# A change to a kernel

A Trainium2 kernel in raw Bass. Each change is traced through the code before it is run; then its result is given, and at the end why.

## The inputs

The reference program's inputs, by name, type and shape:

~~~text
x: float32 [8, 128, 128]
cond_8: float32 [8, 8]
L0_cond_W_base: float32 [128, 128]
L0_cond_b_base: float32 [128]
L0_cond_As: float32 [8, 16, 128]
L0_cond_Bs: float32 [8, 128, 16]
L0_ffn_router_w: float32 [8, 128]
L0_ffn_w1: float32 [8, 512, 128]
L0_ffn_b1: float32 [8, 512]
L0_ffn_w2: float32 [8, 128, 512]
L0_ffn_b2: float32 [8, 128]
L1_cond_W_up: float32 [8, 256, 128]
L1_cond_b_up: float32 [8, 256]
L1_cond_W_gate: float32 [8, 256, 128]
L1_cond_b_gate: float32 [8, 256]
L1_cond_W_down: float32 [8, 128, 256]
L1_cond_b_down: float32 [8, 128]
L1_ffn_Wg: float32 [128, 8]
L1_ffn_W1: float32 [8, 128, 512]
L1_ffn_b1: float32 [8, 512]
L1_ffn_W2: float32 [8, 512, 128]
L1_ffn_b2: float32 [8, 128]
~~~

## The kernel

This version passes the check below. Parts that the changes do not touch are left out, as marked.

~~~python
from contextlib import ExitStack
import numpy as np
import concourse.bass as bass
from concourse import mybir
P = 128
T, C = 1024, 128
NC = T // P
E = 8
R = 16
F = 512
NF = F // P
FW = F + NF
H = 256
K = 2
LORA_SCALE = 32.0 / R
RING = 4
WB_RING = 4
NB = K * T // P
NPAIR = NB + E - 1
# ... lines 20 to 26 stand in the diff
NEG = -3.0e38
F32 = mybir.dt.float32
BF16 = mybir.dt.bfloat16
I32 = mybir.dt.int32
I16 = mybir.dt.int16
U32 = mybir.dt.uint32
ALU = mybir.AluOpType
ACT = mybir.ActivationFunctionType
AX = mybir.AxisListType
_WIDTHS = [("ident", P), ("tri", P), ("iota", P), ("rev", E), ("pcol", 1), ("lt", NC * E), ("le", E),
           ("slotj", NPAIR), ("dval", K * NC), ("cval", NC), ("same", P), ("coarse", 2), ("steps", STEPS)]
# ... lines 38 to 46 left out
WU, WG, WD, BU, BG, BD = 0, H, 2 * H, 3 * H, 3 * H + 2, 3 * H + 4
CW = 3 * H + 5
def constants():
# ... lines 50 to 54 left out
    put("ident", np.eye(P))
    put("tri", p[:, None] < p[None, :])
    put("iota", p[None, :])
    put("rev", E - np.arange(E)[None, :])
    put("pcol", p[:, None])
# ... lines 60 to 67 left out
    put("dval", (P * c + T * k).reshape(1, -1))
    put("cval", P * np.arange(NC)[None, :])
    put("same", p[:, None] // NJ == p[None, :] // NJ)
    put("coarse", (p[:, None] % NJ + 1 + NJ * np.arange(2)[None, :]) * DIGITS[0])
    put("steps", (p[:, None] % NJ + 1) * np.array(DIGITS)[None, :])
    return t
def adaln_moe(nc, xT, x, first, second, rows, w1, w2, cond_w, gate_w, v1, c1, v2, consts, out):
    with ExitStack() as ctx:
        def sb(name, shape, dt=F32):
            return ctx.enter_context(nc.sbuf_tensor(name, shape, dt))
        def sem(name):
            return ctx.enter_context(nc.semaphore(name))
# ... lines 80 to 86 stand in the diff
        first_sb = sb("first_sb", [P, FIRST])
        bT_sb = first_sb[:, BO:BO + E * R]
        rt_sb = first_sb[:, RT:RT + E]
        cr_sb = first_sb[:, CR:CR + NC]
        wb_sb = first_sb[:, WB:WB + C]
        a_sb = first_sb[:, LA:LA + C]
        bb_sb = first_sb[:, BB:BB + 1]
        b_sb = sb("b_sb", [P, C])
        w1_sb = sb("w1_sb", [P, E * FW])
        w2_sb = sb("w2_sb", [P, E * NF * C])
# ... lines 97 to 99 left out
        v1_sb = sb("v1_sb", [P, E, F])
        c1_sb = sb("c1_sb", [P, E * NF])
        v2_sb = sb("v2_sb", [P, E, NF, C])
        c2b_sb = sb("c2b_sb", [P, E, C])
# ... lines 104 to 106 left out
        def const(name):
            a, b = _AT[name]
            return cst[:, a:b]
        tri = sb("tri", [P, P], BF16)
        iota = sb("iota", [P, P], BF16)
        ltle = sb("ltle", [P, NC * E + E], BF16)
        held = sb("held", [P, 1], BF16)
        ones = sb("ones", [P, P], BF16)
        same = sb("same", [P, P], BF16)
# ... lines 116 to 156 left out
        xs = sb("xs", [P, RING, C])
        w1_now = sb("w1_now", [P, WB_RING, FW])
        hT = sb("hT", [P, 2, F])
        y0 = sb("y0", [P, 3 * NC, C])
        yt = sb("yt", [P, 2, C])
        got = sb("got", [P, K, NC, C])
        xa = bsc[:].rearrange("p (c d) -> p c d", c=NC)
# ... lines 164 to 174 stand in the diff
        cexp = sb("cexp", [1, NC], I32)
        x1T = sb("x1T", [P, 2, P])
        su = sb("su", [P, 2, 2, P])
        hid = sb("hid", [P, 2, 2, P])
        dT = w_eff
        row = sb("row", [P, NC, ROW])
        sc = sb("sc", [P, NC, E])
        th = got[:, 0].rearrange("p c d -> p (c d)")
        scT = got[:, 1].rearrange("p c d -> p (c d)")
        reached = bsc[:].bitcast(BF16)[:, 0:T]
# ... lines 185 to 187 left out
        coarse_enough = sb("coarse_enough", [P, 2], BF16)
        enough = sb("enough", [P, 1], BF16)
        tau = sb("tau", [P, 1])
        thr = sb("thr", [P, 1])
        ahead = sb("ahead", [P, 1])
        gteq = sb("gteq", [P, 2, NC * E], BF16)
        pe_ = sb("pe_", [P, NC, E])
        pg_ = sb("pg_", [P, NC, E])
        past = sb("past", [P, NC, E])
        posi = sb("posi", [P, NC * E], I16)
# ... lines 198 to 200 left out
        hlf1h = sb("hlf1h", [P, NC * E, NH], BF16)
        hlfv = sb("hlfv", [P, NC, E, 2, NH], BF16)
        idx1 = sb("idx1", [P, E * NH], I32)
        xg = sb("xg", [P, E * NH, ROW])
        xsT = xg[:].rearrange("p i r -> p (i r)")[:, 0:NB * P]
        xgT = sb("xgT", [P, 2, CAP])
        h1T = sb("h1T", [P, 2, NF, CAP])
        yb = sb("yb", [P, 2, NH, C])
        Y1_RING = NC // NH
        y1 = x_sb[:].rearrange("p (r h) c -> p r h c", h=NH)
        in_first, in_xT, in_const, in_second, in_w1, in_w2, in_x, in_cw = (sem(n) for n in (
            "in_first", "in_xT", "in_const", "in_second", "in_w1", "in_w2", "in_x", "in_cw"))
        in_gw, in_v, in_crow, in_b2, in_c2b = sem("in_gw"), sem("in_v"), sem("in_crow"), sem("in_b2"), sem("in_c2b")
        dve = sem("dve_steps")
        consts_ready = sem("consts_ready")
        cexp_ready = sem("cexp_ready")
        cr2_ready, m1_ready, m1s_ready, g_ready, gmat_ready, logits = (sem(n) for n in (
            "cr2_ready", "m1_ready", "m1s_ready", "g_ready", "gmat_ready", "logits"))
        bsc_ready, w_summed, w_eff_ready, cols_ready = (sem(n) for n in (
            "bsc_ready", "w_summed", "w_eff_ready", "cols_ready"))
        hlf1h_ready, hlfv_ready = sem("hlf1h_ready"), [sem("hlfv_ready_0"), sem("hlfv_ready_1")]
        blk1h_ready, blkv_ready = sem("blk1h_ready"), [sem("blkv_ready_0"), sem("blkv_ready_1")]
        projected, c_tok_ready, rows0_written = sem("projected"), sem("c_tok_ready"), sem("rows0_written")
        mask_ready, prefix, onehots, slots = (sem(n) for n in ("mask_ready", "prefix", "onehots", "slots"))
        idx_ready, exi_ready, shift_ready, exp_ready = (sem(n) for n in (
            "idx_ready", "exi_ready", "shift_ready", "exp_ready"))
        held_in, held_ready, sidx_ready, pairm_ready, y0_cleared, yt_ready = (sem(n) for n in (
            "held_in", "held_ready", "sidx_ready", "pairm_ready", "y0_cleared", "yt_ready"))
        gathered = [sem(f"gathered_{q}") for q in range(RING)]
        x_turned, xsT_ready, w1_now_ready, h_ready, hT_ready, y_ready, y_kept, scattered, xa_ready = (
            sem(n) for n in ("x_turned", "xsT_ready", "w1_now_ready", "h_ready", "hT_ready",
                             "y_ready", "y_kept", "scattered", "xa_ready"))
        PIECES = [(0, 1), (1, 4), (4, NC)]
        got_in = [sem(f"got_in_{h}") for h in range(len(PIECES))]
        x1_ready, x1_turned, x1T_ready, upgate, silu_ready, hid_ready, down, dT_ready = (sem(n) for n in (
            "x1_ready", "x1_turned", "x1T_ready", "upgate", "silu_ready", "hid_ready", "down", "dT_ready"))
        d_turned, row_ready, logits1, tanh_ready, scT_ready, s_turned, sc_ready, rows1_written = (sem(n) for n in (
            "d_turned", "row_ready", "logits1", "tanh_ready", "scT_ready", "s_turned", "sc_ready", "rows1_written"))
        enough_ready, counted, tau_ready, tau_spread, gteq_ready, prefix1, onehot1, slots1, idx1_ready = (sem(n) for n in (
            "enough_ready", "counted", "tau_ready", "tau_spread", "gteq_ready", "prefix1", "onehot1", "slots1", "idx1_ready"))
        gathered1 = [sem(f"gathered1_{e}") for e in range(E)]
        added = [sem(f"added_{e}") for e in range(E)]
# ... lines 243 to 252 stand in the diff
            def load(dst, src, s):
                sp.dma_start(dst, src).then_inc(s, 16)
            load(first_sb[:], first, in_first)
            load(xT_sb[:], xT, in_xT)
            load(cst[:], consts, in_const)
            load(b_sb[:], second, in_second)
            load(crow_sb[:], rows[:, CNR:CNR + NC * E], in_crow)
            load(w1_sb[:], w1, in_w1)
            W2H = 6 * NF * C
            load(w2_sb[:, 0:W2H], w2[:, 0:W2H], in_w2)
# ... lines 263 to 266 left out
            load(w2_sb[:, W2H:], w2[:, W2H:], in_w2)
            load(b2_sb[:], rows[:, B2R:B2R + E * C].to_broadcast([P, E * C]), in_b2)
# ... lines 269 to 274 left out
            for e in range(E):
# ... lines 276 to 278 left out
                load(v1_sb[:, e], v1[:, e * F:(e + 1) * F], in_v)
                load(v2_sb[:, e].rearrange("p f c -> p (f c)"), v2[:, e * NF * C:(e + 1) * NF * C], in_v)
            load(x_sb[:], x.rearrange("(c p) d -> p c d", p=P), in_x)
            load(c2b_sb[:].rearrange("p e c -> p (e c)"), rows[:, C2R:C2R + E * C].to_broadcast([P, E * C]), in_c2b)
            sp.wait_ge(scattered, NB * 16)
            for h, (c0, c1_) in enumerate(PIECES):
# ... lines 285 to 296 stand in the diff
                sp.wait_ge(out_ready, g + 1)
                load(out.rearrange("(c p) d -> p c d", p=P)[:, 4 * g:4 * g + 4], x1[:, 4 * g:4 * g + 4], out_done)
            sp.wait_ge(out_done, 32)
        @block.gpsimd
        def _(pool):
            pool.wait_ge(idx_ready, 1)
# ... lines 303 to 310 left out
            def scatter(b):
                pool.wait_ge(y_kept, min(b + E, NPAIR))
                pool.indirect_dma_start(out=picked, out_offset=rows_at(sidx, b), in_=y0[:, b],
# ... lines 314 to 316 left out
                gather(b)
                if b == LAG:
                    pool.wait_ge(sidx_ready, 1)
                if b >= LAG:
                    scatter(b - LAG)
            for b in range(NB - LAG, NB):
# ... lines 323 to 330 stand in the diff
                    i = e * NH + h
                    pool.indirect_dma_start(out=xg[:, i], out_offset=None, in_=rows1,
                                            in_offset=rows_at(idx1, i)).then_inc(gathered1[e], 16)
            def add(e):
                for h in range(NH):
                    pool.wait_ge(y1_kept, NH * e + h + 1)
                    i = e * NH + h
                    pool.indirect_dma_start(out=plane[e], out_offset=rows_at(idx1, i), in_=y1[:, e % Y1_RING, h],
                                            in_offset=None).then_inc(added[e], 16)
            pool.wait_ge(hlf1h_ready, 1)
            pool.tensor_tensor(hlfv[:, :, :, 1], hlf1h[:].rearrange("p (c e) h -> p c e h", e=E),
                               const("cval").unsqueeze(2).unsqueeze(3).to_broadcast([P, NC, E, NH]), ALU.mult).then_inc(hlfv_ready[1], 1)
# ... lines 343 to 352 stand in the diff
            ident = const("ident")
            def keep_warm(out_bank, n):
                for _ in range(n):
                    pe.matmul(out_bank[:], ones[:], ones[:].unsqueeze(1).to_broadcast([P, 4, P]), start=True, stop=True)
            pe.wait_ge(consts_ready, 1)
            keep_warm(bank[7], 6)
            pe.wait_ge(in_first, 16)
            pe.matmul(bank[0][:, 0:E], bT_sb, rt_sb, start=True, stop=True).then_inc(m1_ready, 1)
            keep_warm(bank[7], 1)
            rt_all = rt_sb.unsqueeze(1).to_broadcast([P, NC, E])
# ... lines 363 to 365 left out
            pe.matmul(bank[1][:, NC * E:2 * NC * E], bb_sb.to_broadcast([P, P]), rt_all, start=True, stop=True).then_inc(g_ready, 1)
            keep_warm(bank[7], 3)
            pe.wait_ge(in_xT, 16)
            pe.wait_ge(gmat_ready, 1)
            for c in range(NC):
                mm = pe.matmul(bank[4][:, E * c:E * c + E], xT_sb[:, P * c:P * c + P], gmat[:, 0, c], start=True, stop=True)
            mm.then_inc(logits, 1)
            pe.wait_ge(in_const, 16)
            for g in range(2):
                pe.matmul(bank[2 + g][:], wb_sb, ident.unsqueeze(1).to_broadcast([P, 4, P]), start=True, stop=False)
# ... lines 376 to 378 left out
            def project(g):
                pe.wait_ge(w_eff_ready, g + 1)
                for c in range(4 * g, 4 * g + 4):
                    mm = pe.matmul(bank[5 + g][:, P * (c % 4):P * (c % 4) + P], xT_sb[:, P * c:P * c + P],
                                   w_eff[:, P * c:P * c + P], start=True, stop=True)
                mm.then_inc(projected, 1)
            def running_counts(out_ap, m, width, last=True):
                pe.matmul(out_ap[:, 0:NC * width], tri[:], m[:, 0:NC * width], start=True, stop=False)
                for d in range(1, NC):
                    pe.matmul(out_ap[:, d * width:NC * width], ones[:], m[:, 0:(NC - d) * width],
                              start=False, stop=last and d == NC - 1)
# ... lines 390 to 393 left out
            pe.matmul(bank[0][0:NC * E, 0:1], m0, ones[:, 0:1], start=True, stop=True).then_inc(held_in, 1)
# ... lines 395 to 405 left out
            for i in range(K * NC):
                mm = pe.matmul(bank[1][:, 0:2 * NB], slot1h[:, :, i], blkv[:, i].rearrange("p v b -> p (v b)"),
                               start=(i == 0), stop=(i == K * NC - 1))
            mm.then_inc(slots, 1)
            keep_warm(bank[3], 24)
            def turn_x(b):
# ... lines 412 to 414 left out
                pe.transpose(bank[b % 2][:, 0:P], xs[:, b % RING], ident).then_inc(x_turned, 1)
# ... lines 416 to 418 left out
            def up(j):
# ... lines 420 to 424 left out
                for f in range(NF):
                    mm = pe.matmul(bank[2 + j % 2][:, P * f:P * f + P], w1_now[:, j % WB_RING, P * f:P * f + P],
                                   xsT[:, bass.ds((j - e) * P, P)], start=True, stop=True)
                mm.then_inc(h_ready, 1)
            def down0(j):
# ... lines 430 to 433 left out
                for f in range(NF):
                    mm = pe.matmul(bank[6 + j % 2][:, 0:C], hT[:, j % 2, P * f:P * f + P],
                                   w2_sb[:, bass.ds(e * (NF * C) + f * C, C)], start=(f == 0), stop=(f == NF - 1))
                mm.then_inc(y_ready, 1)
# ... lines 438 to 452 left out
            def turn_x1(b):
# ... lines 454 to 456 left out
                pe.transpose(bank[0][:, 0:P], x1[:, b], ident).then_inc(x1_turned, 1)
            def up_gate(b):
# ... lines 459 to 461 left out
                for m in range(4):
                    mm = pe.matmul(bank[2 + b % 2][:, P * m:P * m + P], cw_sb[:, b, P * m:P * m + P], x1T[:, b % 2],
                                   start=True, stop=True)
                mm.then_inc(upgate, 1)
            def down1(b):
# ... lines 467 to 469 left out
                for h in range(2):
                    mm = pe.matmul(bank[4 + b % 2][:, 0:P], cw_sb[:, b, WD + P * h:WD + P * h + P],
                                   hid[:, b % 2, h], start=(h == 0), stop=(h == 1))
                mm.then_inc(down, 1)
            def turn_d(b):
                pe.wait_ge(dT_ready, b + 1)
                if b >= 1:
                    pe.wait_ge(row_ready, b)
                pe.transpose(bank[6][:, 0:P], dT[:, P * b:P * b + P], ident).then_inc(d_turned, 1)
                if b >= 2:
                    pe.wait_ge(tanh_ready, b - 1)
                pe.matmul(bank[(7, 1)[b % 2]][:, 0:P], gw_sb[:], dT[:, P * b:P * b + P],
                          start=True, stop=True).then_inc(logits1, 1)
            pe.wait_ge(in_gw, 32)
            for b in range(NC + 3):
                if b < NC:
                    turn_x1(b)
                if 0 <= b - 1 < NC:
                    up_gate(b - 1)
                if 0 <= b - 2 < NC:
# ... lines 490 to 520 stand in the diff
                                   hlfv[:, c, e].rearrange("p v h -> p (v h)"), start=(c == 0), stop=(c == NC - 1))
                mm.then_inc(slots1, 1)
            def turn_xg(e):
                pe.wait_ge(gathered1[e], 16 * NH)
                if e >= 1:
                    pe.wait_ge(xgT_ready, e)
# ... lines 527 to 590 stand in the diff
            act.wait_ge(cr2_ready, 1)
            for c in range(NC):
                act.activation(bsc[:, C * c:C * c + C], b_sb[:], ACT.Identity, scale=cr2[:, c:c + 1]).then_inc(bsc_ready, 1)
            act.wait_ge(in_const, 16)
            act.activation(cols0, const("iota").unsqueeze(2).to_broadcast([P, P, K * NC]), ACT.Copy).then_inc(cols_ready, 1)
            for g in range(2):
                act.wait_ge(w_summed, g + 1)
                act.activation(w_eff[:, 512 * g:512 * g + 512], bank[2 + g][:], ACT.Copy).then_inc(w_eff_ready, 1)
            for g in range(2):
                act.wait_ge(projected, g + 1)
                act.activation(c_tok[:, 4 * g:4 * g + 4].rearrange("p c d -> p (c d)"), bank[5 + g][:], ACT.Copy).then_inc(c_tok_ready, 1)
            act.wait_ge(blk1h_ready, 1)
            act.activation(blkv[:, :, 0], blk1h[:], ACT.Identity, scale=const("pcol")).then_inc(blkv_ready[0], 1)
# ... lines 604 to 607 left out
            act.activation(cols1, const("iota").unsqueeze(2).to_broadcast([P, P, K * NC]), ACT.Copy).then_inc(cols_ready, 1)
            def take_x(b):
                act.wait_ge(x_turned, b + 1)
                act.activation(xsT[:, P * b:P * b + P], bank[b % 2][:, 0:P], ACT.Identity, bias=bb_sb).then_inc(xsT_ready, 1)
            def take_h(j):
# ... lines 613 to 615 left out
                for f in range(NF):
                    ins = act.activation(hT[:, j % 2, P * f:P * f + P], bank[2 + j % 2][:, P * f:P * f + P], ACT.Relu,
                                         bias=w1_now[:, j % WB_RING, F + f:F + f + 1])
                ins.then_inc(hT_ready, 1)
# ... lines 620 to 625 left out
            for h, (c0, c1_) in enumerate(PIECES):
                act.dma_start(got[:, 1, c0:c1_], picked.rearrange("(k c p) d -> k p c d", p=P, k=K)[1, :, c0:c1_]).then_inc(got_in[h], 16)
            def take_x1(b):
# ... lines 629 to 631 left out
                act.activation(x1T[:, b % 2], bank[0][:, 0:P], ACT.Copy).then_inc(x1T_ready, 1)
            def silu(b):
# ... lines 634 to 636 left out
                for h in range(2):
                    ins = act.activation(su[:, b % 2, h], bank[2 + b % 2][:, P * h:P * h + P], ACT.Silu,
                                         bias=cw_sb[:, b, BU + h:BU + h + 1])
                ins.then_inc(silu_ready, 1)
            def take_d(b):
                act.wait_ge(down, b + 1)
                act.activation(dT[:, P * b:P * b + P], bank[4 + b % 2][:, 0:P], ACT.Identity,
                               bias=cw_sb[:, b, BD:BD + 1]).then_inc(dT_ready, 1)
            def take_row(b):
                act.wait_ge(d_turned, b + 1)
                act.activation(row[:, b, 0:C], bank[6][:, 0:P], ACT.Copy).then_inc(row_ready, 1)
            def squash(b):
                act.wait_ge(logits1, b + 1)
                act.activation(th[:, P * b:P * b + P], bank[(7, 1)[b % 2]][:, 0:P], ACT.Tanh, scale=0.5).then_inc(tanh_ready, 1)
# ... lines 651 to 657 left out
                if 0 <= b - 3 < NC:
                    take_row(b - 3)
                    squash(b - 3)
            for g in range(2):
                act.wait_ge(s_turned, g + 1)
                first_of_each = bank[2 + g][:].rearrange("p (c e j) -> p c e j", c=4, j=NJ)[:, :, :, 0]
# ... lines 664 to 697 stand in the diff
            def link(ins):
                done[0] = done[0] + 1
                ins.then_inc(dve, 1)
                v.wait_ge(dve, done[0])
            def bc(ap, dim, n):
                return ap.unsqueeze(dim).to_broadcast([*ap.shape[:dim], n, *ap.shape[dim:]])
            def int_sum(out_ap, in_ap):
                with nc.allow_low_precision(reason="integers, exact in float32"):
                    return v.tensor_reduce(out_ap, in_ap, AX.X, ALU.add)
            v.memset(ones[:], 1.0).then_inc(consts_ready, 1)
            v.wait_ge(in_first, 16)
            v.tensor_scalar(cr2[:], cr_sb, LORA_SCALE, None, ALU.mult).then_inc(cr2_ready, 1)
            v.wait_ge(cr2_ready, 1)
            v.wait_ge(m1_ready, 1)
            v.tensor_tensor(m1s[:], bc(bank[0][:, 0:E], 1, NC), bc(cr2[:], 2, E), ALU.mult).then_inc(m1s_ready, 1)
# ... lines 713 to 715 left out
            v.tensor_copy(tri[:], const("tri"))
            v.tensor_copy(same[:], const("same"))
            v.memset(tau[:], 0.0)
            v.tensor_copy(iota[:], const("iota"))
# ... lines 720 to 722 left out
            link(v.tensor_tensor(lg[:].rearrange("p c e -> p (c e)"), bank[4][:, 0:NC * E],
                                 gmat[:, 1].rearrange("p c e -> p (c e)"), ALU.add))
            for k in range(K):
                src = (lg, lg2)[k]
                link(v.tensor_reduce(top[:, k], src[:], AX.X, ALU.max))
                link(v.tensor_tensor(eq[:], src[:], bc(top[:, k], 2, E), ALU.is_equal))
# ... lines 729 to 733 left out
            v.tensor_tensor(mask[:], sel[:, 0], sel[:, 1], ALU.add).then_inc(mask_ready, 1)
# ... lines 735 to 737 left out
            v.tensor_tensor(shifted[:], lg[:], bc(top[:, 0], 2, E), ALU.subtract).then_inc(shift_ready, 1)
# ... lines 739 to 744 left out
            v.tensor_tensor(blk1h[:], bc(iota[:, 0:NB], 1, K * NC), bc(blk[:], 2, NB), ALU.is_equal).then_inc(blk1h_ready, 1)
            v.wait_ge(blk1h_ready, 1)
            v.tensor_tensor(blkv[:, :, 1], blk1h[:], bc(const("dval"), 2, NB), ALU.mult).then_inc(blkv_ready[1], 1)
            v.wait_ge(cols_ready, 1)
            v.tensor_tensor(slot1h[:], cols0, bc(loc[:], 1, P), ALU.is_equal).then_inc(onehots, 1)
# ... lines 750 to 752 left out
            link(v.tensor_tensor(passed[:], cb[:], const("iota")[:, 0:E], ALU.add))
            link(v.tensor_tensor(pairc[:], bc(passed[:], 1, NPAIR), bc(const("iota")[:, 0:NPAIR], 2, E), ALU.is_lt))
# ... lines 755 to 760 left out
            v.tensor_scalar(gidx[:], sidx[:], T - 1, None, ALU.bitwise_and).then_inc(idx_ready, 1)
# ... lines 762 to 764 left out
            def take_w1(j):
# ... lines 766 to 768 left out
                v.tensor_copy(w1_now[:, j % WB_RING], w1_sb[:, bass.ds(e * FW, FW)]).then_inc(w1_now_ready, 1)
# ... lines 770 to 775 left out
            v.memset(y0[:, 0:NB], 0.0).then_inc(y0_cleared, 1)
# ... lines 777 to 779 left out
            v.tensor_tensor(pairm[:], paire[:], pairx[:], ALU.is_equal).then_inc(pairm_ready, 1)
# ... lines 781 to 785 left out
            v.tensor_scalar(cexp[:], cmax[:], -1.0, float(E), ALU.mult, ALU.add).then_inc(cexp_ready, 1)
            def keep(j):
                e = expert[j]
                v.wait_ge(y_ready, j + 1)
                v.tensor_tensor(yt[:, j % 2], bank[6 + j % 2][:, 0:C], b2_sb[:, bass.ds(e * C, C)],
                                ALU.add).then_inc(yt_ready, 1)
# ... lines 792 to 795 left out
                v.scalar_tensor_tensor(at_b, yt[:, j % 2], pairm[:, j:j + 1], at_b, ALU.mult, ALU.add).then_inc(y_kept, 1)
# ... lines 797 to 813 left out
            def add_first(c):
# ... lines 815 to 817 left out
                v.scalar_tensor_tensor(xa[:, c], got[:, 0, c], wt[:, 0, c:c + 1], x_sb[:, c], ALU.mult, ALU.add).then_inc(xa_ready, 1)
            def add_second(c):
                v.wait_ge(xa_ready, c + 1)
                v.scalar_tensor_tensor(x1[:, c], got[:, 1, c], wt[:, 1, c:c + 1], xa[:, c], ALU.mult, ALU.add).then_inc(x1_ready, 1)
            def gate_up(b):
# ... lines 823 to 825 left out
                for h in range(2):
                    ins = v.scalar_tensor_tensor(hid[:, b % 2, h], bank[2 + b % 2][:, P * (2 + h):P * (3 + h)],
                                                 cw_sb[:, b, BG + h:BG + h + 1], su[:, b % 2, h], ALU.add, ALU.mult)
                ins.then_inc(hid_ready, 1)
            def score_batch(b):
                v.wait_ge(tanh_ready, b + 1)
                now = scT[:, P * b:P * b + P]
                v.tensor_scalar(now, th[:, P * b:P * b + P], 1.0, 0.5, ALU.add, ALU.mult).then_inc(scT_ready, 1)
                v.wait_ge(scT_ready, b + 1)
                for i in range(2):
                    v.tensor_scalar(reached[:, P * i:P * i + P], now, const("coarse")[:, i:i + 1], None, ALU.is_ge, ALU.add,
# ... lines 837 to 856 left out
            steps = const("steps")
            link(v.tensor_reduce(coarse_sum[:], coarse_n[:], AX.X, ALU.add))
            v.tensor_scalar(coarse_enough[:], coarse_sum[:], float(CAP), None, ALU.is_ge).then_inc(enough_ready, 1)
            v.wait_ge(cols_ready, 2)
            for s in range(STEPS):
                if s:
                    link(v.tensor_scalar(reached, scT, thr[:], None, ALU.is_ge, ALU.add, accum_out=count[:]))
                    v.tensor_scalar(enough[:], count[:], float(CAP), None, ALU.is_ge).then_inc(enough_ready, 1)
                early = s + 2 < STEPS
                if early:
# ... lines 867 to 874 stand in the diff
                    link(v.tensor_tensor(thr[:], tau[:], steps[:, s + 1:s + 2], ALU.add))
# ... lines 876 to 882 stand in the diff
            ins = v.tensor_tensor(at, sc[:], bc(tau_all, 1, NC), ALU.is_equal)
            ins.then_inc(gteq_ready, 1)
            v.wait_ge(gteq_ready, 1)
# ... lines 886 to 899 stand in the diff
                v.tensor_tensor(one1[:, e % 2], cols1[:, :, 0:NC], bc(loc1[:, e], 1, P),
                                ALU.is_equal).then_inc(onehot1, 1)
            def index(e):
# ... lines 903 to 946 stand in the diff
    import concourse.bacc as _bacc
    from concourse.bass_utils import run_bass_kernel_spmd as _run
    a = np.asarray
    table = constants()
    xf = a(x).reshape(T, C)
    parts = (P, E, F // P, C)
# ... lines 953 to 956 left out
        a(L1_cond_b_down).reshape(E, P, 1)], axis=2)
    laid_out = {
        "xT": xf.T,
        "x": xf,
        "first": np.concatenate([
            a(L0_cond_Bs).transpose(1, 0, 2).reshape(C, E * R), a(L0_ffn_router_w).T,
            np.repeat(a(cond_8).T, R, axis=0), a(L0_cond_W_base), a(L0_cond_As).reshape(E * R, C),
            a(L0_cond_b_base).reshape(C, 1)], axis=1),
        "second": a(L0_cond_Bs).transpose(0, 2, 1).reshape(E * R, C),
        "w1": np.concatenate([a(L0_ffn_w1).transpose(2, 0, 1), a(L0_ffn_b1).reshape(E, NF, P).transpose(2, 0, 1)],
# ... lines 967 to 969 left out
        "w2": a(L0_ffn_w2).transpose(2, 0, 1).reshape(NF, P, E, C).transpose(1, 2, 0, 3).reshape(P, E * NF * C),
        "cond_w": cond_w,
        "gate_w": np.repeat(a(L1_ffn_Wg), NJ, axis=1),
        "v1": a(L1_ffn_W1).transpose(1, 0, 2).reshape(C, E * F),
        "c1": a(L1_ffn_b1).reshape(E, NF, P).transpose(2, 0, 1).reshape(P, E * NF),
        "v2": a(L1_ffn_W2).reshape(E, NF, P, C).transpose(2, 0, 1, 3).reshape(P, E * NF * C),
# ... lines 976 to 988 left out
~~~

## The check

Each version is built for the chip and then run in the instruction-level simulator with its race detector on. The run must end, and the outputs must be finite and agree with the reference within bounds. A version can fail by a data race, a semaphore race, a deadlock, NaN or inf, wrong values, a read of memory that it has not written, or a refusal by the build. The simulator fills memory that was never written with NaN and refuses most reads of bytes that still belong to an earlier tile.

## Change 1, to the kernel above

~~~diff
--- before.py
+++ after.py
@@ -20,7 +20,8 @@
 CAP = 256
 NH = CAP // P
 ROW = C + E
-PLANES = 6
+SPARSE = 6
+DENSE = E - SPARSE
 NJ = P // E
 DIGITS = [2.0 ** -(5 + 4 * s) for s in range(6)]
 STEPS = len(DIGITS)
@@ -80,7 +81,7 @@
         rows0 = nc.dram_tensor("rows0", (T, C), F32).ap()
         rows1 = nc.dram_tensor("rows1", (T, ROW), F32).ap()
         picked = nc.dram_tensor("picked", (K * T, C), F32).ap()
-        plane = [nc.dram_tensor(f"plane{e}", (T, C), F32).ap() for e in range(PLANES)]
+        plane = [nc.dram_tensor(f"plane{e}", (T, C), F32).ap() for e in range(SPARSE)]
         bank = [ctx.enter_context(nc.psum_tensor(f"bank{i}", [P, 512], F32)) for i in range(8)]
         xT_sb = sb("xT_sb", [P, T])
         x_sb = sb("x_sb", [P, NC, C])
@@ -164,11 +165,9 @@
         cols0 = y0[:, 0:NC].rearrange("p c d -> p (c d)").bitcast(BF16).rearrange("p (s i) -> p s i", i=K * NC)
         cols1 = xT_sb[:].bitcast(BF16).rearrange("p (s i) -> p s i", i=K * NC)
         zero = y0[:, 0:NC].rearrange("p c d -> p (c d)")
-        iota_t = y0[:, NC:2 * NC].rearrange("p c d -> p (c d)")
-        spread1h = [w2_sb[:, 2 * T:3 * T], w2_sb[:, 3 * T:4 * T],
-                    y0[:, 2 * NC:3 * NC].rearrange("p c d -> p (c d)"), hT[:].rearrange("p r f -> p (r f)")]
-        idx1f = sb("idx1f", [P, (E - PLANES) * NH])
-        part = [(w1_sb, w2_sb)[e // 4][:, T * (e % 4):T * (e % 4) + T] for e in range(PLANES)]
+        yd = w2_sb[:, 2 * T:4 * T].rearrange("p (e c d) -> p e c d", e=DENSE, c=NC)
+        wd = sb("wd", [P, NC, DENSE])
+        part = [(w1_sb, w2_sb)[e // 4][:, T * (e % 4):T * (e % 4) + T] for e in range(SPARSE)]
         x1 = c_tok
         carg = sb("carg", [1, NC, E])
         cmax = sb("cmax", [1, NC])
@@ -243,10 +242,18 @@
         xg_turned, xgT_ready, h1_ready, h1T_ready, y1_ready, y1_kept, y1_sent = (sem(n) for n in (
             "xg_turned", "xgT_ready", "h1_ready", "h1T_ready", "y1_ready", "y1_kept", "y1_sent"))
         zero_ready, zeroed, out_ready, out_done = sem("zero_ready"), sem("zeroed"), sem("out_ready"), sem("out_done")
-        part_in = [sem(f"part_in_{e}") for e in range(PLANES)]
-        iota_ready, spread_ready, summed = sem("iota_ready"), sem("spread_ready"), sem("summed")
-        AHEAD = 4
+        part_in = [sem(f"part_in_{e}") for e in range(SPARSE)]
+        yd_kept = sem("yd_kept")
         GATHERS_AHEAD = 5
+        CHUNKS = T // CAP
+        HEAD = 6
+        UNITS = DENSE * CHUNKS + SPARSE
+        unit = [(True, SPARSE + d // CHUNKS, d % CHUNKS) for d in range(DENSE * CHUNKS)]
+        unit[HEAD:HEAD] = [(False, e, 0) for e in range(SPARSE)]
+        TAIL = range(HEAD + SPARSE, UNITS)
+        UP_BANKS = (4, 5, 2, 3)
+        def y_bank(n, h):
+            return 6 + n % 2 if n < HEAD else (6, 7, 1)[(NH * (n - HEAD) + h) % 3]
         block = ctx.enter_context(nc.Block())
         @block.sync
         def _(sp):
@@ -285,12 +292,12 @@
                 load(got[:, 0, c0:c1_], picked.rearrange("(k c p) d -> k p c d", p=P, k=K)[0, :, c0:c1_], got_in[h])
             sp.wait_ge(x1_ready, NC)
             sp.wait_ge(zero_ready, 1)
-            for e in range(PLANES):
+            for e in range(SPARSE):
                 load(plane[e].rearrange("(p r) d -> p (r d)", p=P), zero, zeroed)
             sp.wait_ge(row_ready, NC)
             sp.wait_ge(sc_ready, 2)
             load(rows1.rearrange("(c p) d -> p c d", p=P), row[:], rows1_written)
-            for e in range(PLANES):
+            for e in range(SPARSE):
                 sp.wait_ge(added[e], 16 * NH)
                 load(part[e].rearrange("p (c d) -> p c d", d=C), plane[e].rearrange("(c p) d -> p c d", p=P), part_in[e])
             for g in range(2):
@@ -323,8 +330,6 @@
                 scatter(b)
             pool.wait_ge(got_in[0], 32)
             pool.memset(zero, 0.0).then_inc(zero_ready, 1)
-            pool.iota(iota_t, [[1, T]], base=0, channel_multiplier=0,
-                      allow_small_or_imprecise_dtypes=True).then_inc(iota_ready, 1)
             def gather1(e):
                 pool.wait_ge(idx1_ready, e + 1)
                 for h in range(NH):
@@ -343,10 +348,10 @@
             pool.wait_ge(rows1_written, 16)
             for e in range(GATHERS_AHEAD):
                 gather1(e)
-            pool.wait_ge(zeroed, 16 * PLANES)
-            for e in range(PLANES):
+            pool.wait_ge(zeroed, 16 * SPARSE)
+            for e in range(SPARSE):
                 add(e)
-                if e + GATHERS_AHEAD < E:
+                if e + GATHERS_AHEAD < SPARSE:
                     gather1(e + GATHERS_AHEAD)
         @block.tensor
         def _(pe):
@@ -490,31 +495,38 @@
                     down1(b - 2)
                 if 0 <= b - 3 < NC:
                     turn_d(b - 3)
-            for c in range(NC):
-                pe.wait_ge(scT_ready, c + 1)
-                mm = pe.transpose(bank[2 + c // 4][:, P * (c % 4):P * (c % 4) + P], scT[:, P * c:P * c + P], ident)
-                if c % 4 == 3:
-                    mm.then_inc(s_turned, 1)
-            pe.wait_ge(enough_ready, 1)
-            for i in range(2):
-                mm = pe.matmul(bank[4][:, 0:1], same[:], coarse_enough[:, i:i + 1], start=(i == 0), stop=(i == 1))
-            mm.then_inc(counted, 1)
-            for s in range(1, STEPS):
+            def turn_scores(g):
+                for c in range(4 * g, 4 * g + 4):
+                    pe.wait_ge(scT_ready, c + 1)
+                    mm = pe.transpose(bank[2 + g][:, P * (c % 4):P * (c % 4) + P], scT[:, P * c:P * c + P], ident)
+                mm.then_inc(s_turned, 1)
+            def count_experts(s):
                 pe.wait_ge(enough_ready, s + 1)
-                pe.matmul(bank[4][:, 0:1], same[:], enough[:], start=True, stop=True).then_inc(counted, 1)
-            pe.wait_ge(tau_ready, 1)
-            pe.transpose(bank[5][:, 0:P], tau[:].to_broadcast([P, P]), ident).then_inc(tau_spread, 1)
-            pe.wait_ge(gteq_ready, 1)
-            running_counts(bank[2][:, 0:NC * E], gteq[:, 0], E)
-            for d in range(NC):
-                pe.matmul(bank[3][:, 0:NC * E], ones[:], gteq[:, 0, d * E:(d + 1) * E].unsqueeze(1).to_broadcast([P, NC, E]),
-                          start=(d == 0), stop=False)
-            for d in range(1, NC):
-                pe.matmul(bank[3][:, d * E:NC * E], ones[:], gteq[:, 1, 0:(NC - d) * E], start=False, stop=False)
-            pe.matmul(bank[3][:, 0:NC * E], tri[:], gteq[:, 1], start=False, stop=True).then_inc(prefix1, 1)
+                if s == 0:
+                    for i in range(2):
+                        mm = pe.matmul(bank[1][:, 0:1], same[:], coarse_enough[:, i:i + 1], start=(i == 0), stop=(i == 1))
+                else:
+                    mm = pe.matmul(bank[1][:, 0:1], same[:], enough[:], start=True, stop=True)
+                mm.then_inc(counted, 1)
+            def spread_tau():
+                pe.wait_ge(tau_ready, 1)
+                pe.transpose(bank[0][:, 0:P], tau[:].to_broadcast([P, P]), ident).then_inc(tau_spread, 1)
+            def count_ahead():
+                pe.wait_ge(gteq_ready, 1)
+                gt_out, at_out = bank[1][:, P:P + NC * E], bank[0][:, P:P + NC * E]
+                running_counts(gt_out, gteq[:, 0], E)
+                for d in range(NC):
+                    pe.matmul(at_out, ones[:], gteq[:, 0, d * E:(d + 1) * E].unsqueeze(1).to_broadcast([P, NC, E]),
+                              start=(d == 0), stop=False)
+                for d in range(1, NC):
+                    pe.matmul(at_out[:, d * E:NC * E], ones[:], gteq[:, 1, 0:(NC - d) * E], start=False, stop=False)
+                pe.matmul(at_out, tri[:], gteq[:, 1], start=False, stop=True).then_inc(prefix1, 1)
             def find_slots(e):
                 pe.wait_ge(onehot1, e + 1)
-                if e:
+                if e == 0:
+                    for hlfv_part in hlfv_ready:
+                        pe.wait_ge(hlfv_part, 1)
+                else:
                     pe.wait_ge(idx1_ready, e)
                 for c in range(NC):
                     mm = pe.matmul(bank[1][:, 0:2 * NH], one1[:, e % 2, :, c],
@@ -527,64 +539,91 @@
                 for h in range(NH):
                     mm = pe.transpose(bank[0][:, P * h:P * h + P], xg[:, e * NH + h, 0:C], ident)
                 mm.then_inc(xg_turned, 1)
-            def up1(e, h):
-                pe.wait_ge(xgT_ready, e + 1)
-                u = 2 * e + h
-                if u >= 3:
-                    pe.wait_ge(h1T_ready, 2 * (u - 3) + 2)
+            def up1(n, h):
+                dense, e, q = unit[n]
+                rows_in = dT[:, CAP * q:CAP * q + CAP] if dense else xgT[:, e % 2]
+                if not dense:
+                    pe.wait_ge(xgT_ready, e + 1)
+                u = 2 * n + h
+                if u in (2, 3):
+                    pe.wait_ge(sc_ready, u - 1)
+                if u >= 4:
+                    pe.wait_ge(h1T_ready, 2 * (u - 4) + 2)
                 for f in range(2):
                     fc = 2 * h + f
-                    mm = pe.matmul(bank[2 + u % 3][:, CAP * f:CAP * f + CAP], v1_sb[:, e, P * fc:P * fc + P],
-                                   xgT[:, e % 2], start=True, stop=True)
+                    mm = pe.matmul(bank[UP_BANKS[u % 4]][:, CAP * f:CAP * f + CAP], v1_sb[:, e, P * fc:P * fc + P],
+                                   rows_in, start=True, stop=True)
                 mm.then_inc(h1_ready, 1)
-            def down_e(e):
-                pe.wait_ge(h1T_ready, 4 * (e + 1))
+            def down_e(n, h):
+                dense, e, q = unit[n]
+                pe.wait_ge(h1T_ready, 4 * (n + 1))
+                if n == 0:
+                    pe.wait_ge(row_ready, NC)
+                if 2 <= n < HEAD:
+                    pe.wait_ge(yd_kept, n - 1)
+                if n == HEAD:
+                    pe.wait_ge(yd_kept, HEAD)
+                if NH * (n - HEAD) + h >= 3:
+                    pe.wait_ge(y1_ready, NH * (n - HEAD) + h - 2)
+                for f in range(NF):
+                    mm = pe.matmul(bank[y_bank(n, h)][:, C * h:C * h + C], h1T[:, n % 2, f, P * h:P * h + P],
+                                   v2_sb[:, e, f], start=(f == 0), stop=(f == NF - 1))
+                mm.then_inc(y1_sent, 1)
+            pe.wait_ge(in_v, 16 * 2 * E)
+            up1(0, 0)
+            turn_scores(0)
+            count_experts(0)
+            up1(0, 1)
+            turn_scores(1)
+            count_experts(1)
+            up1(1, 0)
+            down_e(0, 0)
+            down_e(0, 1)
+            count_experts(2)
+            up1(1, 1)
+            up1(2, 0)
+            down_e(1, 0)
+            count_experts(3)
+            down_e(1, 1)
+            up1(2, 1)
+            up1(3, 0)
+            count_experts(4)
+            down_e(2, 0)
+            down_e(2, 1)
+            up1(3, 1)
+            count_experts(5)
+            up1(4, 0)
+            spread_tau()
+            down_e(3, 0)
+            count_ahead()
+            down_e(3, 1)
+            up1(4, 1)
+            up1(5, 0)
+            find_slots(0)
+            down_e(4, 0)
+            find_slots(1)
+            down_e(4, 1)
+            find_slots(2)
+            up1(5, 1)
+            find_slots(3)
+            down_e(5, 0)
+            find_slots(4)
+            down_e(5, 1)
+            find_slots(5)
+            turn_xg(0)
+            up1(HEAD, 0)
+            turn_xg(1)
+            up1(HEAD, 1)
+            for n in range(HEAD + 1, UNITS):
+                e = n - HEAD
+                if e + 1 < SPARSE:
+                    turn_xg(e + 1)
+                up1(n, 0)
                 for h in range(NH):
-                    if e >= 1:
-                        pe.wait_ge(y1_ready, NH * (e - 1) + h + 1)
-                    for f in range(NF):
-                        mm = pe.matmul(bank[6 + h][:, 0:C], h1T[:, e % 2, f, P * h:P * h + P],
-                                       v2_sb[:, e, f], start=(f == 0), stop=(f == NF - 1))
-                    mm.then_inc(y1_sent, 1)
-            def spread_out(e):
-                for h in range(NH):
-                    n = (e - PLANES) * NH + h
-                    pe.wait_ge(spread_ready, n + 1)
-                    pe.wait_ge(y1_kept, NH * e + h + 1)
-                    for c in range(NC):
-                        mm = pe.matmul(bank[(1, 5)[c // 4]][:, P * (c % 4):P * (c % 4) + P], spread1h[n][:, P * c:P * c + P],
-                                       y1[:, e % Y1_RING, h], start=(n == 0 and c % 4 == 0), stop=(n == (E - PLANES) * NH - 1 and c % 4 == 3))
-                        if n == (E - PLANES) * NH - 1 and c % 4 == 3:
-                            mm.then_inc(summed, 1)
-            pe.wait_ge(in_v, 16 * 2 * E)
-            keep_warm(bank[7], 6)
-            for hlfv_part in hlfv_ready:
-                pe.wait_ge(hlfv_part, 1)
-            for e in range(AHEAD):
-                find_slots(e)
-                keep_warm(bank[7], 3)
-            turn_xg(0)
-            up1(0, 0)
-            find_slots(AHEAD)
-            up1(0, 1)
-            find_slots(AHEAD + 1)
-            turn_xg(1)
-            find_slots(AHEAD + 2)
-            down_e(0)
-            up1(1, 0)
-            turn_xg(2)
-            up1(1, 1)
-            find_slots(AHEAD + 3)
-            for e in range(2, E):
-                if e + 1 < E:
-                    turn_xg(e + 1)
-                up1(e, 0)
-                down_e(e - 1)
-                up1(e, 1)
-                if e > PLANES:
-                    spread_out(e - 1)
-            down_e(E - 1)
-            spread_out(E - 1)
+                    down_e(n - 1, h)
+                up1(n, 1)
+            for h in range(NH):
+                down_e(UNITS - 1, h)
         @block.scalar
         def _(act):
             act.wait_ge(in_second, 16)
@@ -664,34 +703,32 @@
                 act.activation(sc[:, 4 * g:4 * g + 4], first_of_each, ACT.Copy)
                 act.activation(row[:, 4 * g:4 * g + 4, C:ROW], first_of_each, ACT.Copy).then_inc(sc_ready, 1)
             act.activation(scrap[:], bb_sb, ACT.Gelu)
-            act.wait_ge(hlf1h_ready, 1)
-            act.activation(hlfv[:, :, :, 0].rearrange("p c e h -> p (c e) h"), hlf1h[:], ACT.Identity,
-                           scale=const("pcol")).then_inc(hlfv_ready[0], 1)
             def take_xg(e):
                 act.wait_ge(xg_turned, e + 1)
                 if e >= 2:
-                    act.wait_ge(h1_ready, 2 * (e - 1))
+                    act.wait_ge(h1_ready, 2 * (HEAD + e - 1))
                 act.activation(xgT[:, e % 2], bank[0][:, 0:CAP], ACT.Copy).then_inc(xgT_ready, 1)
-            def gelu(e, h):
-                if e >= 2:
-                    act.wait_ge(y1_sent, NH * (e - 1))
-                act.wait_ge(h1_ready, 2 * e + h + 1)
+            def gelu(n, h):
+                e = unit[n][1]
+                if n >= 2:
+                    act.wait_ge(y1_sent, NH * (n - 1))
+                act.wait_ge(h1_ready, 2 * n + h + 1)
                 for f in range(2):
                     fc = 2 * h + f
-                    act.activation(h1T[:, e % 2, fc], bank[2 + (2 * e + h) % 3][:, CAP * f:CAP * f + CAP],
+                    act.activation(h1T[:, n % 2, fc], bank[UP_BANKS[(2 * n + h) % 4]][:, CAP * f:CAP * f + CAP],
                                    ACT.Gelu, bias=c1_sb[:, e * NF + fc:e * NF + fc + 1]).then_inc(h1T_ready, 1)
-            take_xg(0)
-            gelu(0, 0)
-            gelu(0, 1)
-            take_xg(1)
-            gelu(1, 0)
-            take_xg(2)
-            gelu(1, 1)
-            for e in range(2, E):
-                if e + 1 < E:
-                    take_xg(e + 1)
-                for h in range(2):
-                    gelu(e, h)
+            def take_yd(n):
+                _, e, q = unit[n]
+                act.wait_ge(y1_sent, NH * n + NH)
+                act.activation(yd[:, e - SPARSE, NH * q:NH * q + NH], bank[6 + n % 2][:, 0:NH * C], ACT.Copy).then_inc(yd_kept, 1)
+            for n in range(UNITS):
+                gelu(n, 0)
+                if 1 <= n <= HEAD:
+                    take_yd(n - 1)
+                e = n - HEAD + 1
+                gelu(n, 1)
+                if 0 <= e < SPARSE:
+                    take_xg(e)
         @block.vector
         def _(v):
             done = [0]
@@ -867,8 +904,8 @@
                     link(v.tensor_tensor(ahead[:], tau[:], steps[:, s + 1:s + 2], ALU.add))
                 v.wait_ge(counted, s + 1)
                 if early:
-                    v.scalar_tensor_tensor(thr[:], bank[4][:, 0:1], DIGITS[s], ahead[:], ALU.mult, ALU.add)
-                ins = v.scalar_tensor_tensor(tau[:], bank[4][:, 0:1], DIGITS[s], tau[:], ALU.mult, ALU.add)
+                    v.scalar_tensor_tensor(thr[:], bank[1][:, 0:1], DIGITS[s], ahead[:], ALU.mult, ALU.add)
+                ins = v.scalar_tensor_tensor(tau[:], bank[1][:, 0:1], DIGITS[s], tau[:], ALU.mult, ALU.add)
                 if s + 1 < STEPS:
                     link(ins)
                 if s + 2 == STEPS:
@@ -876,7 +913,7 @@
             ins.then_inc(tau_ready, 1)
             v.wait_ge(tau_spread, 1)
             v.wait_ge(sc_ready, 2)
-            tau_all = bank[5][:, 0:P].rearrange("p (e j) -> p e j", j=NJ)[:, :, 0]
+            tau_all = bank[0][:, 0:P].rearrange("p (e j) -> p e j", j=NJ)[:, :, 0]
             gt = gteq[:, 0].rearrange("p (c e) -> p c e", e=E)
             at = gteq[:, 1].rearrange("p (c e) -> p c e", e=E)
             v.tensor_tensor(gt, sc[:], bc(tau_all, 1, NC), ALU.is_gt)
@@ -886,14 +923,17 @@
             link(v.tensor_tensor(pg_[:], gt, at, ALU.add))
             link(v.tensor_scalar(past[:], pg_[:], -float(T), float(T), ALU.mult, ALU.add))
             v.wait_ge(prefix1, 1)
-            link(v.tensor_tensor(pg_[:], bank[2][:, 0:NC * E].rearrange("p (c e) -> p c e", e=E), gt, ALU.mult))
+            link(v.tensor_tensor(pg_[:], bank[1][:, P:P + NC * E].rearrange("p (c e) -> p c e", e=E), gt, ALU.mult))
             v.tensor_tensor(pg_[:], pg_[:], past[:], ALU.add)
-            link(v.tensor_tensor(pe_[:], bank[3][:, 0:NC * E].rearrange("p (c e) -> p c e", e=E), at, ALU.mult))
+            link(v.tensor_tensor(pe_[:], bank[0][:, P:P + NC * E].rearrange("p (c e) -> p c e", e=E), at, ALU.mult))
             link(v.tensor_tensor(posi[:].rearrange("p (c e) -> p c e", e=E), pg_[:], pe_[:], ALU.add))
             v.tensor_scalar(half[:], posi[:], 7, None, ALU.logical_shift_right)
             link(v.tensor_scalar(loc1[:].rearrange("p e c -> p c e"), posi[:].rearrange("p (c e) -> p c e", e=E), P - 1, None,
                                  ALU.bitwise_and))
             v.tensor_tensor(hlf1h[:], bc(iota[:, 0:NH], 1, NC * E), bc(half[:], 2, NH), ALU.is_equal).then_inc(hlf1h_ready, 1)
+            v.wait_ge(hlf1h_ready, 1)
+            v.tensor_scalar(hlfv[:, :, :, 0].rearrange("p c e h -> p (c e) h"), hlf1h[:], const("pcol"), None,
+                            ALU.mult).then_inc(hlfv_ready[0], 1)
             def place(e):
                 if e >= 2:
                     v.wait_ge(slots1, e - 1)
@@ -903,44 +943,65 @@
                 v.wait_ge(slots1, e + 1)
                 int_sum(idx1[:, NH * e:NH * e + NH],
                         bank[1][:, 0:2 * NH].rearrange("p (v h) -> p h v", v=2)).then_inc(idx1_ready, 1)
-            def spread_rows():
-                v.wait_ge(idx1_ready, E)
-                v.wait_ge(iota_ready, 1)
-                link(v.tensor_copy(idx1f[:], idx1[:, PLANES * NH:E * NH]))
-                for n in range((E - PLANES) * NH):
-                    v.tensor_scalar(spread1h[n], iota_t, idx1f[:, n:n + 1], None, ALU.is_equal).then_inc(spread_ready, 1)
+            def with_bias(n, h):
+                v.wait_ge(y1_sent, NH * n + h + 1)
+                v.tensor_tensor(yb[:, n % 2, h], bank[y_bank(n, h)][:, C * h:C * h + C], c2b_sb[:, unit[n][1]],
+                                ALU.add).then_inc(y1_ready, 1)
+                v.wait_ge(y1_ready, NH * (n - HEAD) + h + 1)
             def score(e, h):
-                v.wait_ge(y1_sent, NH * e + h + 1)
                 if Y1_RING <= e:
                     v.wait_ge(added[e - Y1_RING], 16 * NH)
-                v.tensor_tensor(yb[:, e % 2, h], bank[6 + h][:, 0:C], c2b_sb[:, e], ALU.add).then_inc(y1_ready, 1)
-                v.wait_ge(y1_ready, NH * e + h + 1)
-                v.tensor_scalar(y1[:, e % Y1_RING, h], yb[:, e % 2, h], xg[:, e * NH + h, C + e:C + e + 1], None,
+                with_bias(HEAD + e, h)
+                v.tensor_scalar(y1[:, e % Y1_RING, h], yb[:, (HEAD + e) % 2, h], xg[:, e * NH + h, C + e:C + e + 1], None,
                                 ALU.mult).then_inc(y1_kept, 1)
             acc = x1[:].rearrange("p c d -> p (c d)")
             def take_part(e):
                 v.wait_ge(part_in[e], 16)
                 link(v.tensor_tensor(acc, acc, part[e], ALU.add))
+            def add_dense(d, c, src):
+                return v.scalar_tensor_tensor(x1[:, c], src, wd[:, c, d:d + 1], x1[:, c], ALU.mult, ALU.add)
+            def take_dense(d, chunks):
+                c0, c1_ = NH * chunks[0], NH * chunks[-1] + NH
+                v.wait_ge(yd_kept, CHUNKS * d + chunks[-1] + 1)
+                now = yd[:, d, c0:c1_]
+                link(v.tensor_tensor(now, now, bc(c2b_sb[:, SPARSE + d], 1, c1_ - c0), ALU.add))
+                for c in range(c0, c1_):
+                    ins = add_dense(d, c, yd[:, d, c])
+                link(ins)
             v.wait_ge(in_c2b, 16)
-            for e in range(E - 1):
+            for e in range(SPARSE):
                 place(e)
                 index(e)
-            place(E - 1)
-            for e in range(E):
+            link(v.scalar_tensor_tensor(wd[:], posi[:].rearrange("p (c e) -> p c e", e=E)[:, :, SPARSE:E], float(CAP),
+                                        sc[:, :, SPARSE:E], ALU.is_lt, ALU.mult))
+            for d in range(HEAD // CHUNKS):
+                take_dense(d, range(CHUNKS))
+            if HEAD % CHUNKS:
+                take_dense(HEAD // CHUNKS, range(HEAD % CHUNKS))
+            for e in range(SPARSE):
                 for h in range(NH):
                     score(e, h)
-                if e == 0:
-                    index(E - 1)
-                if e == 2:
-                    spread_rows()
                 if e >= 3:
                     take_part(e - 3)
-            for e in range(E - 3, PLANES):
+            for e in range(SPARSE - 3, SPARSE - 1):
                 take_part(e)
-            for g in range(2):
-                v.wait_ge(summed, g + 1)
-                v.tensor_tensor(acc[:, 512 * g:512 * g + 512], acc[:, 512 * g:512 * g + 512], bank[(1, 5)[g]][:],
-                                ALU.add).then_inc(out_ready, 1)
+            for n in TAIL:
+                _, e, q = unit[n]
+                if n == TAIL[-1]:
+                    v.wait_ge(part_in[SPARSE - 1], 16)
+                    for g in range(2):
+                        ins = v.tensor_tensor(acc[:, 512 * g:512 * g + 512], acc[:, 512 * g:512 * g + 512],
+                                              part[SPARSE - 1][:, 512 * g:512 * g + 512], ALU.add)
+                        if g == 0:
+                            ins.then_inc(out_ready, 1)
+                        else:
+                            link(ins)
+                for h in range(NH):
+                    with_bias(n, h)
+                    ins = add_dense(e - SPARSE, NH * q + h, yb[:, n % 2, h])
+                if n < TAIL[-1]:
+                    link(ins)
+            ins.then_inc(out_ready, 1)
 def kernel(x, cond_8, L0_cond_W_base, L0_cond_b_base, L0_cond_As, L0_cond_Bs, L0_ffn_router_w, L0_ffn_w1,
            L0_ffn_b1, L0_ffn_w2, L0_ffn_b2, L1_cond_W_up, L1_cond_b_up, L1_cond_W_gate, L1_cond_b_gate,
            L1_cond_W_down, L1_cond_b_down, L1_ffn_Wg, L1_ffn_W1, L1_ffn_b1, L1_ffn_W2, L1_ffn_b2):
~~~

### Trace

1. Hunks in order.
- Constants: `PLANES` becomes `SPARSE = 6`, `DENSE = 2`; planes, `part` and `part_in` are sized by `SPARSE`.
- Buffers: `iota_t`, `spread1h`, `idx1f` go; `yd` (a view of `w2_sb[:, 2T:4T]`) and `wd` arrive.
- Semaphores and schedule: `yd_kept`; `CHUNKS`, `HEAD`, `UNITS`, `unit`, `TAIL`, `UP_BANKS`, `y_bank`.
- Sync: loop bounds only. Pool: iota removed, gathers stop at 6.
- PE: score turns in banks 2/3, counts in bank 1 column 0, tau in bank 0, prefixes in banks 1 and 0 from column 128, slots in bank 1, `up1` in banks 4,5,2,3, `down_e` in banks 6,7,1.
- ACT: `hlfv` part 0 leaves; `gelu`, `take_yd`, `take_xg` are reordered.
- DVE: reads banks 1 and 0; writes `hlfv` part 0; `with_bias`, `take_dense`, tail, `out_ready`.

2. Numbers. `CHUNKS = 4`, `UNITS = 8 + 6 = 14`. Units 0..5 are dense (6,0),(6,1),(6,2),(6,3),(7,0),(7,1); 6..11 are sparse experts 0..5; 12 and 13 are (7,2),(7,3). `TAIL = range(12, 14)`. Every dense chunk appears once.

3. Does `yd` collide with `part`? `part[4]` and `part[5]` are `w2_sb[:, 0:2T]`; `yd` is 2T..4T, and `E*NF*C` is 4096 = 4T. The view has 2·8·128 = 2048 columns. Disjoint and in bounds. `up1` on dense units reads `dT`; `turn_d` on the PE has already done `pe.wait_ge(dT_ready, b + 1)` up to 8, which also frees banks 4 and 5 from `take_d`.

4. Up banks. u=0 takes bank 4, u=1 bank 5, u=2 bank 2 under `sc_ready` 1, u=3 bank 3 under `sc_ready` 2. Each `sc_ready` is on the second copy out of that bank. u=4 waits `h1T_ready` 2, both gelus of u=0; u=27 waits 48, which is u=23. The ring closes.

5. Bank 1 for the counts: its last old reader is `squash(7)`. `enough_ready` 1 comes from DVE after `v.wait_ge(tanh_ready, b + 1)` for all b, so ACT has read. Each later count waits `enough_ready` s+1, issued after the linked reads of `bank[1][:, 0:1]`. Bank 0 for tau: `take_x1(7)` is covered by the earlier up_gate work, whose waits are left out; the later `dT_ready` 8 depends on that chain.

6. Prefix regions. PE starts after `gteq_ready`, set after both reads of `tau_all`. The group in bank 1 columns 128..191 closes, then the one in bank 0 does. DVE reads both after `prefix1`. `find_slots(0)` clears bank 1's bits only after `onehot1` 1 and `hlfv_ready`, which follow those reads. `turn_xg(0)` overwrites bank 0 later still. Nothing is open twice.

7. Dense down. n=0 writes bank 6 after `row_ready` 8, columns 0:128 then 128:256; ACT reads only after `y1_sent` 2. n=1 writes bank 7, whose `squash(6)` read is behind `enough_ready`. n=2 waits `yd_kept` 1, n=5 waits 4, n=6 waits 6. Banks 6 and 7 are safe there.

8. Does it hang? ACT order near the switch: `gelu(5,0)`, `take_yd(4)` needs `y1_sent` 10, given by `down_e(4,1)`, issued before `down_e(5,0)`, which needs `h1T_ready` 24. Then `gelu(5,1)`, `take_xg(0)`, `gelu(6,0)`, `take_yd(5)`, `gelu(6,1)`, `take_xg(1)`. PE: `down_e(5,1)`, `turn_xg(0)`, `up1(6,0)`, `turn_xg(1)`, `up1(6,1)`, `turn_xg(2)` needing `xgT_ready` 2, `up1(7,0)`, `down_e(6)` needing `yd_kept` 6. All are met. `gather1(5)` follows `add(0)`, needing `y1_kept` 2; DVE's `score(0,*)` needs `yd_kept` 6 and `y1_sent` 14. `turn_xg(5)` comes at n=10. No cycle.

9. Sparse down banks. With i = 2(n-6)+h, `y_bank` gives 6,7,1,6,7,1,... The wait is `if NH * (n - HEAD) + h >= 3: pe.wait_ge(y1_ready, ... - 2)`. For i=3 it waits `y1_ready` 1, the read of i=0; for i=15 it waits 13, the read of i=12. Within the ring this is right. What of the first user of each bank? i=0 and i=1 (banks 6, 7) have `yd_kept` 6. i=2 is `down_e(7, 0)`: `bank[1][:, 0:128]`, with no `y1_ready` wait since 2 < 3, and no `n == HEAD` wait that names bank 1.

10. Who read bank 1 last? `index(5)` on DVE: `v.wait_ge(slots1, e + 1)`, then `int_sum(... bank[1][:, 0:2 * NH] ...).then_inc(idx1_ready, 1)`, making `idx1_ready` 6. `find_slots(5)` waits only `idx1_ready` 5, which is `index(4)`. Every PE wait between it and `down_e(7,0)` must now be tried.
- `turn_xg(0..3)`: `gathered1[0..3]`. The pool issued gather 3 after `idx1_ready` 4. The wait for 5 stands after gather 3's issue, and 6 only after `add(0)`.
- `turn_xg`'s `xgT_ready`: from ACT, which waits `xg_turned` and `h1_ready`, both PE's.
- `up1(6..8)`: `xgT_ready` and `h1T_ready`; ACT's `gelu` waits `y1_sent` and `h1_ready`, again PE's.
- `down_e(6)`: `yd_kept` 6, from ACT after `y1_sent` 12.
- `down_e(7,0)`: `h1T_ready` 32, ACT again.
No wait carries DVE progress beyond `index(3)` after gather 3, or `index(4)` through `find_slots(5)`. The first that does is `down_e(7,1)`'s `y1_ready` 1, one instruction group too late.

11. So DVE's read of bank 1 columns 0..3 and PE's `start=True` write of columns 0..127 are unordered. The PSUM page says a TensorE write and a VectorE read of one bank and quadrant at the same time collide, and that guarding is by semaphore per bank and quadrant. The write usually comes much later in time, but time is no edge. The removed `spread_out` also used bank 1, behind `spread_ready`, which followed `v.wait_ge(idx1_ready, E)`; that edge has gone with the block.

12. Remaining places. Bank 1's later users, i=5, 8, 11, 14, are behind `y1_ready`. `yb[:, n % 2, h]` is written and read by DVE alone, with a wait on `y1_ready`. `wd` is linked before use; `posi` is linked earlier; unselected rows are pushed up by T so `is_lt` 256 drops them. `take_dense(0, 0..3)` waits `yd_kept` 4, `take_dense(1, 0..1)` waits 6. The first half of the output is complete at the first `out_ready`, since units 12 and 13 touch only chunks 4..7. DVE's `hlfv` part 0 uses an SBUF `pcol` scalar, which is legal, and pool writes only part 1. The parts are added once each: 0..2, then 3 and 4, then 5.

13. Weighing: values, banks' accumulation and progress all trace clean. One pair lacks an order on every schedule: `index(5)` reading bank 1 against `down_e(7, 0)` writing it. A detector that follows semaphore edges should report it; only one judging by actual overlap in time would let it by. The forecast is a data race on PSUM bank 1.

Verdict before the run: it fails with a data race (chance of passing: 14 in 100).

### Result

The version failed with a data race.

~~~text
PsumBankConflict: PSUM bank conflict (core 0): PE WRITE(bank1) and the earlier DVE READ(bank1) both use PSUM bank 1, partitions 0-31, and nothing orders them: the earlier instruction is DVE instruction #233 and engine PE is only synchronized with DVE instructions through #232.
Prior Instruction I-3981 : DVE TensorReduce wait:S[slots1]>=6 out=[dt.int32@idx1_set+10:[[16, 128], [1, 2]]] in=[dt.float32@bank1_set:[[512, 128], [1, 2], [2, 2]]] op=AluOpType.add axis=AxisListType.X  update:S[idx1_ready]++1
Current Instruction I-2274 :  PE Matmult wait:S[h1T_ready]>=32 out=[dt.float32@bank1_set:[[512, 128], [1, 128]]] in=[dt.float32@v2_sb_set+512:[[4096, 128], [1, 128]], dt.float32@h1T_set+1024:[[2048, 128], [1, 128]]] start_tensor_calc=True stop_tensor_calc=False tile_size=(128, 128) tile_position=(0, 0) 
~~~

## Trying a fix

Steps 9 to 11 found it: DVE instruction #233, `index(5)` raising `idx1_ready` to 6, is unordered with I-2274, `down_e(7, 0)` after `h1T_ready` 32, on bank 1. PE's order ends at #232. A repair must make PE wait for that last read before its first sparse bank 1 write.

~~~diff
--- before.py
+++ after.py
@@ -564,4 +564,6 @@
                 if n == HEAD:
                     pe.wait_ge(yd_kept, HEAD)
+                if NH * (n - HEAD) + h == 2:
+                    pe.wait_ge(idx1_ready, SPARSE)
                 if NH * (n - HEAD) + h >= 3:
                     pe.wait_ge(y1_ready, NH * (n - HEAD) + h - 2)
~~~

`idx1_ready` reaches 6 only when `index(5)` has read bank 1, so the write of `down_e(7, 0)` is ordered after it. The read needs `slots1` 6 from `find_slots(5)`, which PE issued earlier, so no cycle arises. Later bank 1 writes already wait on `y1_ready`. The remaining risk is a fault behind the first, likely at waits in left-out lines; the printed dense and tail paths trace clean. Chance of passing: 84 in 100.

The patched version passed the check.

The run confirms that the race is gone and that nothing else failed the check; the patched version was not run on a chip. The patch cures the fault: the wait stands directly before the first write of bank 1 by the sparse down ring and counts `index(5)`. It gives up only a start of that write ahead of the read, and no part of the change.

## Why change 1 failed

The deciding rule, from the PSUM page of the Trainium skill, is that a TensorE write and a VectorE read of one bank and quadrant need an order. Before the change, `spread_out` was the next writer of bank 1, and the `spread_ready` counts that it waited for were raised only after DVE's `v.wait_ge(idx1_ready, E)`. On a chip an overlap would raise `PSUM_COLLISION` and could corrupt indices; whether it overlaps is not run.

The trace in hindsight. Steps 9 and 10 decided it and named the exact pair, reader and writer. Step 10 holds two false statements. "`find_slots(5)` waits only `idx1_ready` 5": it also waits `onehot1` 6. "No wait carries DVE progress beyond `index(3)` after gather 3, or `index(4)` through `find_slots(5)`": that `onehot1` wait reaches `place(5)`, one DVE instruction short of the read. The conclusion stands. The result settles step 13's doubt whether the detector follows edges or overlap in time. Step 5 rested on left-out waits for bank 0's earlier reader. The pass of the patched version is consistent with the other closures; it settles nothing about the chip.

To carry over. When a change puts a ring of PSUM banks over a bank that held something else, check that the first use of each ring member is ordered, by its own wait or through a chain of waits, after the bank's last old access from another engine, since a ring wait that starts at the fourth use covers none of them. When a block is removed, list which bank its waits had protected.
